# A change to a kernel

A Trainium2 kernel in raw Bass. Each change is traced through the code before it is run; then its result is given, and at the end why.

## The inputs

From the reference program:

~~~python
kernel_name = 'mk_gnn_preln_d4_gnn_r8_2d5fc3'
~~~

The reference program's inputs, by name, type and shape:

~~~text
x: float32 [6250, 64]
src: int32 [200000]
dst: int32 [200000]
edge_attr_32: float32 [200000, 32]
L0_gnn_W1: float32 [64, 64]
L0_gnn_b1: float32 [64]
L0_gnn_W2: float32 [64, 64]
L0_gnn_b2: float32 [64]
L1_gnn_We_k: float32 [64, 1, 64]
L1_gnn_We_b: float32 [1, 64]
L1_gnn_Ws_k: float32 [64, 64]
L1_gnn_Ws_b: float32 [64]
L1_gnn_Wr_k: float32 [64, 1, 64]
L1_gnn_Wr_b: float32 [1, 64]
L1_gnn_Wa_k: float32 [64, 1]
L1_gnn_Wa_b: float32 [1]
L2_gnn_w_self1: float32 [64, 64]
L2_gnn_b_self1: float32 [64]
L2_gnn_w_s2d1: float32 [64, 64]
L2_gnn_b_s2d1: float32 [64]
L2_gnn_w_d2s1: float32 [64, 64]
L2_gnn_b_d2s1: float32 [64]
L2_gnn_w_self2: float32 [64, 64]
L2_gnn_b_self2: float32 [64]
L2_gnn_w_s2d2: float32 [64, 64]
L2_gnn_b_s2d2: float32 [64]
L2_gnn_w_d2s2: float32 [64, 64]
L2_gnn_b_d2s2: float32 [64]
L3_gnn_W1n: float32 [64, 128]
L3_gnn_b1n: float32 [128]
L3_gnn_W2n: float32 [128, 64]
L3_gnn_b2n: float32 [64]
L3_gnn_W1e: float32 [32, 64]
L3_gnn_b1e: float32 [64]
L3_gnn_W2e: float32 [64, 64]
L3_gnn_b2e: float32 [64]
L3_gnn_res_w: float32 [1]
L3_gnn_dp_scale: float32 [1]
L3_gnn_gamma: float32 [64]
L3_gnn_beta: float32 [64]
~~~

## The kernel

This version passes the check below. Parts that the changes do not touch are left out, as marked.

~~~python
from contextlib import ExitStack
import concourse.bass as bass
from concourse import mybir
ALU = mybir.AluOpType
ACT = mybir.ActivationFunctionType
AX_X = mybir.AxisListType.X
F32 = mybir.dt.float32
BF16 = mybir.dt.bfloat16
I32 = mybir.dt.int32
P = 128
N_NODES, D, E_EDGES, DE = 6250, 64, 200000, 32
NT = 49
NP = NT * P
# ... lines 14 to 20 stand in the diff
EP = G * GE
T = G * GT
GH = G // 2
SHIFT = 13
PITCH = 1 << SHIFT
TAG = 0x40000000
LESS = 2048.0
EPS = 1e-5
BIG = 1e30
assert NP >= N_NODES and G % 2 == 0 and GE + NP <= PITCH and LESS > GE
class Steps:
    def __init__(self, eng, sem, base=0, turn=0, per=0):
        self.eng, self.sem, self.base, self.turn, self.per, self.n = eng, sem, base, turn, per, 0
    def did(self, instruction, by=1):
        instruction.then_inc(self.sem, by)
        self.n += by
    def wait(self):
        self.eng.wait_ge(self.sem, self.turn * self.per + self.base + self.n)
    def link(self, instruction):
        self.did(instruction)
        self.wait()
def prefetch_row(dram, row, width):
    return dram.rearrange("(a n) -> a n", a=1)[:, bass.ds(row, width)].to_broadcast([P, width])
def build_program(nc, a, out, dbg):
    top = ExitStack()
    passing = {"scope": ExitStack(), "numbers": []}
    def sem(name, keep=False):
        if keep:
            return top.enter_context(nc.semaphore(name))
        handle = passing["scope"].enter_context(nc.semaphore(name))
        passing["numbers"].append(handle)
        return handle
    def end_phase():
# ... lines 54 to 78 left out
    def keep(name, shape, dt):
        return top.enter_context(nc.sbuf_tensor(name, shape, dt))
    x_sb = keep("x_sb", [P, NT, D], F32)
    y_sb = keep("y_sb", [P, NT, D], F32)
    h_sb = keep("h_sb", [P, NT, D], F32)
    t_sb = keep("t_sb", [P, NT, D], F32)
    h3 = keep("h3", [P, NT, 3 * D], BF16)
# ... lines 86 to 100 left out
    with ExitStack() as c:
        def sb(name, shape, dt):
            return c.enter_context(nc.sbuf_tensor(name, shape, dt))
# ... lines 104 to 113 left out
        with nc.Block() as block:
# ... lines 115 to 135 left out
            def _(act):
                act.wait_ge(vs, 1)
                with act.Fori(0, NT) as i:
                    act.dma_start(adj_rows[bass.ds(i * P, P), 0:NP], zero_b[:]).then_inc(zr, 16)
# ... lines 140 to 162 left out
    with ExitStack() as c:
        def sb(name, shape, dt):
            return c.enter_context(nc.sbuf_tensor(name, shape, dt))
# ... lines 166 to 169 left out
        earlier = sb("earlier", [P, 2 * GE - P], F32)
# ... lines 171 to 181 left out
        with nc.Block() as block:
# ... lines 183 to 206 left out
            def _(dve):
# ... lines 208 to 214 left out
                def turn(i, first):
                    t = Steps(dve, vs1, turn=i, per=5 * 2)
                    for b in range(2):
                        dve.wait_ge(rows[b], i * 16 + 16)
                        for k in range(GT):
                            col = bass.ds((i * 2 + b) * GT + k, 1)
                            w = earlier[:, GE - P - k * P:2 * GE - P - k * P]
                            last = nc.vector.scalar_tensor_tensor(
                                out=junk[:, k, :], in0=key_row[:, b, :].bitcast(F32), scalar=key_c[:, col].bitcast(F32),
                                in1=w, op0=ALU.is_equal, op1=ALU.mult, accum_out=tally[:, b, k:k + 1])
# ... lines 225 to 229 left out
                        t.link(nc.vector.tensor_scalar(slot[:, b, :], key_c[:, bass.ds((i * 2 + b) * GT, GT)], TAG - 1, None,
# ... lines 231 to 239 left out
            def _(pool):
# ... lines 241 to 245 left out
                def turn(i, first):
                    for b in range(2):
# ... lines 248 to 252 left out
                        for k in range(GT):
                            nc.gpsimd.indirect_dma_start(
                                adj_d, bass.IndirectOffsetOnAxis(ap=slot[:, b, k:k + 1], axis=0),
# ... lines 256 to 263 left out
    with ExitStack() as c:
        def sb(name, shape, dt):
            return c.enter_context(nc.sbuf_tensor(name, shape, dt))
        R_IN = 3
        blk = sb("blk", [P, R_IN, NB, BW], BF16)
        blkT = sb("blkT", [P, R_IN, NB, BW], BF16)
        in_part = sb("in_part", [P, NT, NBLK], F32)
        out_part = sb("out_part", [P, NT, NBLK], F32)
        psT = [c.enter_context(nc.psum_tensor(f"psT{j}", [P, BW], BF16)) for j in range(NB)]
# ... lines 273 to 278 left out
        with nc.Block() as block:
            @block.sync
            def _(sp):
                def turn(i, first):
                    for C in range(NBLK):
                        if not (first and C < R_IN):
                            sp.wait_ge(turned, before(C, i) * NB)
                            sp.wait_ge(summed, before(C, i))
                        sp.dma_start(blk[:, C % R_IN], adj_rows[bass.ds(i * BW, BW), C * BW:(C + 1) * BW]
# ... lines 288 to 292 left out
            def _(pe):
                def turn(i, first):
                    for C in range(NBLK):
                        pe.wait_ge(loaded[C % R_IN], i * (16 * uses[C % R_IN]) + 16 * (C // R_IN + 1))
                        for j in range(NB):
                            if not (first and C == 0):
                                pe.wait_ge(moved, i * (NBLK * NB) + ((C - 1) * NB + j + 1))
                            for t in range(NB):
                                mm = nc.tensor.transpose(psT[j][:, t * P:(t + 1) * P],
                                                         blk[:, C % R_IN, t, j * P:(j + 1) * P], identb[:])
                            mm.then_inc(turned, 1)
# ... lines 304 to 307 left out
            def _(act):
                def turn(i, first):
                    for C in range(NBLK):
# ... lines 311 to 313 left out
                        for j in range(NB):
                            act.wait_ge(turned, i * (NBLK * NB) + (C * NB + j + 1))
                            nc.scalar.activation(blkT[:, C % R_IN, j, :], psT[j][:], ACT.Copy,
                                                 accum_out=out_part[:, C * NB + j, bass.ds(i, 1)]).then_inc(moved, 1)
                        act.wait_ge(moved, i * (NBLK * NB) + ((C + 1) * NB))
                        act.dma_start(adjT_d[C * BW:(C + 1) * BW, bass.ds(i * BW, BW)].rearrange("(t p) s -> p t s", p=P),
# ... lines 320 to 326 left out
            def _(dve):
                with dve.Fori(0, NBLK) as i:
                    for C in range(NBLK):
                        dve.wait_ge(loaded[C % R_IN], i * (16 * uses[C % R_IN]) + 16 * (C // R_IN + 1))
                        nc.vector.tensor_reduce(in_part[:, bass.ds(i * NB, NB), C], blk[:, C % R_IN], AX_X,
                                                ALU.add).then_inc(summed, 1)
                dve.wait_ge(summed, NBLK * NBLK)
                dve.wait_ge(moved, NBLK * NBLK * NB)
# ... lines 335 to 337 left out
    with ExitStack() as c:
        def sb(name, shape, dt):
            return c.enter_context(nc.sbuf_tensor(name, shape, dt))
# ... lines 341 to 352 left out
        low = sb("low", [P, NT], F32)
        alive = sb("alive", [P, NT], F32)
        ps_in = c.enter_context(nc.psum_tensor("ps_in", [P, NT], F32))
        ps_tot = c.enter_context(nc.psum_tensor("ps_tot", [P, NT], F32))
        vs, pl, mm_s, rooted = sem("n_dve"), sem("n_pool"), sem("n_pe"), sem("n_root")
        with nc.Block() as block:
# ... lines 359 to 376 left out
            def _(dve):
# ... lines 378 to 390 left out
                s.link(nc.vector.tensor_tensor_scan(cum_t[:], ones[:, 0:NT], tot[:], 0.0, ALU.mult, ALU.add))
# ... lines 392 to 406 left out
                s.link(nc.vector.tensor_scalar(low[:], ei[:, 1, :], float(P - 1), None, ALU.not_equal))
                s.link(nc.vector.tensor_scalar(alive[:], deg_in[:], 0.0, None, ALU.is_gt))
                s.link(nc.vector.tensor_mul(own_end[:], low[:], alive[:]))
# ... lines 410 to 413 left out
    def each(row):
        return row.unsqueeze(2).to_broadcast([P, NT, D])
    def along(vector):
        return vector.unsqueeze(1).to_broadcast([P, NT, D])
    def row_of(name, width=D):
        return a[name].rearrange("(a n) -> a n", a=1).to_broadcast([P, width])
    def split(s):
        for part in range(3):
            src = h_sb if part == 0 else t_sb
            s.link(nc.vector.tensor_copy(h3[:, :, part * D:(part + 1) * D], src[:]))
            if part < 2:
                s.link(nc.vector.tensor_sub(t_sb[:], src[:], h3[:, :, part * D:(part + 1) * D]))
    def norm_phase(tag, scale, with_split):
        with ExitStack() as c:
            mean = c.enter_context(nc.sbuf_tensor(f"mean{tag}", [P, NT], F32))
            var = c.enter_context(nc.sbuf_tensor(f"var{tag}", [P, NT], F32))
            std = c.enter_context(nc.sbuf_tensor(f"std{tag}", [P, NT], F32))
            rstd = c.enter_context(nc.sbuf_tensor(f"rstd{tag}", [P, NT], F32))
            vs, rooted = sem(f"ln_dve{tag}"), sem(f"ln_root{tag}")
            with nc.Block() as block:
                @block.scalar
                def _(act):
                    act.wait_ge(vs, 6)
                    nc.scalar.sqrt(std[:], var[:]).then_inc(rooted, 1)
                @block.vector
                def _(dve):
                    s = Steps(dve, vs)
                    s.link(nc.vector.tensor_reduce(mean[:], x_sb[:], AX_X, ALU.add))
                    s.link(nc.vector.tensor_scalar_mul(mean[:], mean[:], 1.0 / D))
                    s.link(nc.vector.tensor_sub(h_sb[:], x_sb[:], each(mean[:])))
                    s.link(nc.vector.tensor_mul(t_sb[:], h_sb[:], h_sb[:]))
                    s.link(nc.vector.tensor_reduce(var[:], t_sb[:], AX_X, ALU.add))
                    s.link(nc.vector.tensor_scalar(var[:], var[:], 1.0 / D, EPS, ALU.mult, ALU.add))
                    dve.wait_ge(rooted, 1)
                    s.link(nc.vector.reciprocal(rstd[:], std[:]))
                    if scale is not None:
                        s.link(nc.vector.tensor_mul(rstd[:], rstd[:], scale[:]))
                    s.link(nc.vector.tensor_scalar_max(h_sb[:], h_sb[:], 0.0))
                    s.link(nc.vector.tensor_mul(h_sb[:], h_sb[:], each(rstd[:])))
                    if with_split:
                        split(s)
        end_phase()
    sw_load = [sem(f"s_load{q}", keep=True) for q in range(4)]
    sw_used, sw_high, sw_low, sw_made, sw_taken, sw_w, sw_chain = (
        sem(n, keep=True) for n in ("s_used", "s_high", "s_low", "s_made", "s_taken", "s_weights", "s_chain"))
    sweeps = [0]
    def sweep(matrix, weight, scale, accumulate):
        n = sweeps[0]
        sweeps[0] += 1
        RING = 4
        uses = [len(range(q, NBLK, RING)) for q in range(RING)]
# ... lines 465 to 479 stand in the diff
            with nc.Block() as block:
                @block.sync
                def _(sp):
                    sp.dma_start(w2[0:D, :], a[weight]).then_inc(sw_w, 16)
                    sp.dma_start(w2[D:P, :], a[weight]).then_inc(sw_w, 16)
                    def turn(i, first):
                        for kb in range(NBLK):
                            if not (first and kb < RING):
                                sp.wait_ge(sw_used, before(kb, i))
                            sp.dma_start(ring[:, kb % RING], matrix[kb * BW:(kb + 1) * BW, bass.ds(i * BW, BW)]
                                         .rearrange("(t p) s -> p t s", p=P)).then_inc(sw_load[kb % RING], 16)
                    turn(0, True)
                    with sp.Fori(1, NBLK) as i:
                        turn(i, False)
                @block.tensor
                def _(pe):
                    pe.wait_ge(sw_w, 32 * (n + 1))
                    with pe.Fori(0, NBLK) as i:
                        pe.wait_ge(sw_high, i + (tb + 1))
                        pe.wait_ge(sw_low, i + (tb + 1))
                        for kb in range(NBLK):
                            q = kb % RING
# ... lines 502 to 521 stand in the diff
                    if n == 0:
# ... lines 523 to 529 stand in the diff
                        dve.sem_inc(sw_high, 1)
# ... lines 531 to 546 stand in the diff
            ld, vs = sem(f"bias_load{tag}"), sem(f"bias_dve{tag}")
            with nc.Block() as block:
                @block.sync
                def _(sp):
                    for r, name in enumerate(biases):
                        sp.dma_start(rows[:, r, :], row_of(name)).then_inc(ld, 16)
                @block.vector
                def _(dve):
                    dve.wait_ge(ld, 16 * len(biases))
                    work(Steps(dve, vs), rows)
        end_phase()
    norm_phase("0", norm_out, True)
    sweep(adjT_d, "L0_gnn_W1", norm_in, False)
    def between(s, rows):
        s.link(nc.vector.tensor_add(h_sb[:], y_sb[:], along(rows[:, 0, :])))
        s.link(nc.vector.tensor_scalar_max(h_sb[:], h_sb[:], 0.0))
        s.link(nc.vector.tensor_mul(h_sb[:], h_sb[:], each(norm_out[:])))
        split(s)
    bias_phase("0a", ["L0_gnn_b1"], None, between)
    sweep(adjT_d, "L0_gnn_W2", norm_in, False)
    def close0(s, rows):
        s.link(nc.vector.tensor_add(x_sb[:], x_sb[:], y_sb[:]))
        s.link(nc.vector.tensor_add(x_sb[:], x_sb[:], along(rows[:, 0, :])))
    bias_phase("0b", ["L0_gnn_b2"], None, close0)
    if dbg and dbg["stop"] == "L0":
        return finish_debug(nc, top, sem, dbg, {"x": x_sb[:]})
    def node_product(tag, width, fill, local=(), stores=(), hidden=False, prepare=None, extra_bias=None, factor=None):
        per_bank = min(NB, 512 // width)
        banks = -(-NB // per_bank)
        with ExitStack() as c:
            def sb(name, shape, dt=F32):
                return c.enter_context(nc.sbuf_tensor(name + tag, shape, dt))
            wid = P if hidden else width
            wcat = sb("wcat", [D + 1, wid])
            hst = sb("hst", [P, NB, D])
            hT = sb("hT", [D + 1, BW])
            stage = sb("stage", [P, NB, width])
            ps_x = c.enter_context(nc.psum_tensor("ps_x" + tag, [D, 2, 512], F32))
            ps_m = c.enter_context(nc.psum_tensor("ps_m" + tag, [P, banks, 512], F32))
            if hidden:
# ... lines 587 to 594 stand in the diff
            hid_made, hid_out, hid_act, prep, chain = (
                sem(f"{n}{tag}") for n in ("np_hid", "np_hidout", "np_hidact", "np_prep", "np_chain"))
            extra = prepare(c) if prepare else None
            loads = [0]
            with nc.Block() as block:
                @block.sync
                def _(sp):
                    loads[0] = 16 * fill(sp, wcat, wl, extra)
                    if hidden:
                        sp.dma_start(w2n[:], a["L3_gnn_W2n"]).then_inc(wl, 16)
                        sp.dma_start(b2n[:], row_of("L3_gnn_b2n")).then_inc(wl, 16)
                        sp.dma_start(dps[:], row_of("L3_gnn_dp_scale", 1)).then_inc(wl, 16)
                        loads[0] += 48
                    def turn(i):
                        sp.wait_ge(taken, i + 1)
                        for cols, rows in stores:
                            sp.dma_start(rows[bass.ds(i * BW, BW), :].rearrange("(t p) d -> p t d", p=P),
                                         stage[:, :, cols]).then_inc(stored, 16)
                    if stores:
                        with sp.Fori(0, NBLK) as i:
                            turn(i)
                        sp.wait_ge(stored, 16 * len(stores) * NBLK)
                @block.tensor
                def _(pe):
                    pe.wait_ge(wl, loads[0])
                    if extra is not None:
                        extra["pe"](pe, prep)
                    def turn(i, first):
                        pe.wait_ge(copied, i + 1)
                        pe.nop(nofuse=True)
                        for j in range(NB):
                            tr = nc.tensor.transpose(ps_x[:, j // 4, (j % 4) * P:(j % 4 + 1) * P], hst[:, j, :], ident[:])
                        tr.then_inc(turned, 1)
                        pe.wait_ge(moved, i * 2 + 2)
# ... lines 629 to 644 stand in the diff
                        mm.then_inc(made, 1)
                    turn(0, True)
                    with pe.Fori(1, NBLK) as i:
                        turn(i, False)
                @block.scalar
                def _(act):
                    def turn(i, first):
                        act.wait_ge(turned, i + 1)
                        if not first:
                            act.wait_ge(made, i)
                        nc.scalar.copy(hT[0:D, 0:512], ps_x[:, 0, :]).then_inc(moved, 1)
# ... lines 656 to 662 stand in the diff
                @block.vector
                def _(dve):
                    nc.vector.memset(hT[D:D + 1, :], 1.0).then_inc(prep, 1)
                    if extra is not None:
                        extra["dve"](dve, prep, wl, loads[0])
                    else:
                        dve.sem_inc(prep, 1)
                    dve.wait_ge(wl, loads[0])
                    def turn(i, first):
                        nodes = bass.ds(i * NB, NB)
                        if not first:
# ... lines 674 to 682 stand in the diff
                        ct = Steps(dve, chain, turn=i, per=banks + (2 if hidden else 0))
                        for b in range(banks):
                            w = min(per_bank, NB - b * per_bank)
                            ct.did(nc.vector.tensor_copy(
                                stage[:, b * per_bank:b * per_bank + w, :],
                                ps_m[:, b, 0:w * width].rearrange("p (j f) -> p j f", j=w)))
                        ct.wait()
                        if hidden:
                            ct.link(nc.vector.tensor_add(stage[:], stage[:], b2n[:].unsqueeze(1).to_broadcast([P, NB, D])))
                            ct.link(nc.vector.tensor_scalar(stage[:], stage[:], dps[:, 0:1], None, ALU.mult))
                        for cols, keep_in in local:
                            nc.vector.tensor_copy(keep_in[:, nodes, :], stage[:, :, cols]).then_inc(sw_chain, 1)
                        dve.nop(nofuse=True)
                        dve.sem_inc(taken, 1)
                    turn(0, True)
                    with dve.Fori(1, NBLK) as i:
                        turn(i, False)
        end_phase()
    def dst_rows(g):
        return dstf_d[1:EP + 1].rearrange("(a n) -> a n", a=1)[:, bass.ds(g * GE, GE)].to_broadcast([P, GE])
    def part_rows(table, g):
        return table[bass.ds(g * GE, GE), :].rearrange("(p k) d -> p (k d)", p=P)
    def collect(tag, finish):
        with ExitStack() as c:
            def sb(name, shape, dt=F32):
                return c.enter_context(nc.sbuf_tensor(name + tag, shape, dt))
            last_row = sb("last_row", [P, 2, GT * D])
            iota_i = sb("iota_i", [P, P], I32)
            iota_f = sb("iota_f", [P, P])
            shifted = sb("shifted", [P, NT, 2 * GT])
            node0 = sb("node0", [P, NT])
            node0_i = sb("node0_i", [P, NT], I32)
            hot = sb("hot", [P, 2, 2 * GT, P])
            ps_c = c.enter_context(nc.psum_tensor("ps_c" + tag, [P, 2, 512], F32))
# ... lines 717 to 719 left out
            with nc.Block() as block:
# ... lines 721 to 726 left out
                def _(pool):
                    nc.gpsimd.iota(iota_i[:], pattern=[[1, P]], base=0, channel_multiplier=0).then_inc(pl, 1)
                    nc.gpsimd.iota(node0_i[:], pattern=[[P, NT]], base=0, channel_multiplier=0).then_inc(pl, 1)
                    for t in range(NT):
                        nc.gpsimd.indirect_dma_start(y_sb[:, t, :], None, part_d,
                                                     bass.IndirectOffsetOnAxis(ap=end_row[:, t:t + 1], axis=0)).then_inc(got, 16)
                @block.tensor
                def _(pe):
                    pe.wait_ge(ld, 32)
                    def node_tile(t2, i, first):
# ... lines 737 to 739 left out
                        for q in range(2 * GT):
                            mm = nc.tensor.matmul(ps_c[:, t2, 0:D], hot[0:GH, t2, q, :],
                                                  last_row[0:GH, q // GT, (q % GT) * D:(q % GT + 1) * D],
                                                  start=q == 0, stop=q == 2 * GT - 1)
                        mm.then_inc(picked, 1)
# ... lines 745 to 751 left out
                def _(dve):
# ... lines 753 to 756 left out
                    s.link(nc.vector.tensor_sub(
                        shifted[0:GH], last_id[0:GH].rearrange("p h k -> p (h k)").unsqueeze(1).to_broadcast([GH, NT, 2 * GT]),
                        node0[0:GH, :].unsqueeze(2).to_broadcast([GH, NT, 2 * GT])))
                    dve.wait_ge(got, 16 * NT)
                    s.link(nc.vector.tensor_mul(y_sb[:], y_sb[:], each(own_end[:])))
                    def node_tile(t2, i, first):
                        if not first:
                            dve.wait_ge(picked, i - 1)
                        one = iota_f[0:GH, :].unsqueeze(1).to_broadcast([GH, 2 * GT, P])
                        at = shifted[0:GH, bass.ds(i, 1), :].rearrange("p a q -> p (a q)").unsqueeze(2) \
                            .to_broadcast([GH, 2 * GT, P])
                        nc.vector.tensor_tensor(hot[0:GH, t2], one, at, ALU.is_equal).then_inc(hots, 1)
                    def take(t2, i):
                        dve.wait_ge(picked, i + 1)
                        node = y_sb[:, bass.ds(i, 1), :].rearrange("p a d -> p (a d)")
# ... lines 772 to 786 left out
    def l1_prepare(c):
        weT = c.enter_context(nc.sbuf_tensor("weT", [D, D + 1], F32))
        ws = c.enter_context(nc.sbuf_tensor("ws", [D, D], F32))
        wsb = c.enter_context(nc.sbuf_tensor("wsb", [D + 1, D], F32))
        ps_w = c.enter_context(nc.psum_tensor("ps_w", [D + 1, D], F32))
# ... lines 792 to 794 left out
        def dve(eng, prep, wl, loads):
            eng.wait_ge(wl, loads)
            eng.wait_ge(fused, 1)
            nc.vector.tensor_copy(both["wcat"][:, 0:D], ps_w[:]).then_inc(fused, 1)
            eng.wait_ge(fused, 2)
            nc.vector.tensor_add(both["wcat"][D:D + 1, 0:D], both["wcat"][D:D + 1, 0:D], wsb[D:D + 1, :]).then_inc(prep, 1)
        both = {"pe": pe, "dve": dve, "weT": weT, "ws": ws, "wsb": wsb}
        return both
    def l1_fill(sp, wcat, wl, extra):
        extra["wcat"] = wcat
        for dst, src in ((wcat[0:D, D:2 * D], a["L1_gnn_We_k"].rearrange("f h d -> f (h d)")),
                         (wcat[D:D + 1, D:2 * D], a["L1_gnn_We_b"]),
                         (wcat[0:D, 2 * D:3 * D], a["L1_gnn_Wr_k"].rearrange("f h d -> f (h d)")),
                         (wcat[D:D + 1, 2 * D:3 * D], a["L1_gnn_Wr_b"]),
# ... lines 809 to 813 left out
    node_product("n1", 3 * D, l1_fill, local=[(slice(2 * D, 3 * D), y_sb)],
                 stores=[(slice(0, 2 * D), send_d), (slice(2 * D, 3 * D), recv_d)], prepare=l1_prepare)
    with ExitStack() as c:
        tile_first = c.enter_context(nc.sbuf_tensor("tile_first", [P, 2, GT, D], F32))
        put, got, wrote = sem("z_put", keep=True), sem("z_got", keep=True), sem("z_wrote")
        with nc.Block() as block:
            @block.gpsimd
            def _(pool):
                for h in range(2):
                    for k in range(GT):
                        nc.gpsimd.indirect_dma_start(
                            tile_first[0:GH, h, k, :], None, recv_d,
                            bass.IndirectOffsetOnAxis(ap=first_id[0:GH, h, k:k + 1], axis=0)).then_inc(got, 16)
                for t in range(NT):
                    nc.gpsimd.indirect_dma_start(recvz_d, bass.IndirectOffsetOnAxis(ap=start_row[:, t:t + 1], axis=0),
                                                 y_sb[:, t, :], None).then_inc(put, 16)
# ... lines 830 to 839 left out
    logit = logit_scope.enter_context(nc.sbuf_tensor("logit", [P, T], F32))
    with ExitStack() as c:
        def sb(name, shape, dt=F32):
            return c.enter_context(nc.sbuf_tensor(name, shape, dt))
# ... lines 844 to 847 left out
        same = sb("same", [P, 2, GT, P])
# ... lines 849 to 857 left out
        two = sb("two", [P, 1])
        ps_r = c.enter_context(nc.psum_tensor("ps_r", [P, 2, 512], F32))
# ... lines 860 to 866 left out
        with nc.Block() as block:
            @block.sync
            def _(sp):
                sp.dma_start(wa[:], a["L1_gnn_Wa_k"].rearrange("m o -> o m").to_broadcast([P, D])).then_inc(wl, 16)
# ... lines 871 to 882 left out
            def _(pool):
                def turn(i, first):
                    for b in range(2):
# ... lines 886 to 892 left out
                        for k in range(GT):
                            nc.gpsimd.indirect_dma_start(
                                sent[:, b, k, :], None, send_d,
                                bass.IndirectOffsetOnAxis(ap=idx[:, b, k:k + 1], axis=0)).then_inc(gathered[b], 16)
# ... lines 897 to 900 left out
            def _(pe):
                def turn(i, first):
                    for b in range(2):
# ... lines 904 to 907 left out
                        for k in range(GT):
                            mm = nc.tensor.matmul(ps_r[:, b, k * D:(k + 1) * D], same[:, b, k, :],
                                                  zrow[:, b, k * D:(k + 1) * D], start=True, stop=True)
                        mm.then_inc(spread, 1)
# ... lines 912 to 915 left out
            def _(act):
                nc.scalar.preload_act_table_set("natural_log_exp_and_others")
                act.wait_ge(dened, 1)
                def turn(i, first):
                    for b in range(2):
# ... lines 921 to 923 left out
                        nc.scalar.copy(pack[:, b, :].rearrange("p (k d) -> p k d", d=D), sent[:, b, :, D:2 * D]) \
                            .then_inc(packed, 1)
                        act.wait_ge(packed, i * 2 + (b + 1))
                        act.dma_start(emb_d[bass.ds(i * 2 + b, 1)].rearrange("a p f -> p (a f)"), pack[:, b, :]) \
# ... lines 928 to 933 left out
                        nc.scalar.activation(den[:, b, :], den[:, b, :], ACT.Exp, scale=-1.0).then_inc(inverted, 1)
# ... lines 935 to 940 left out
            def _(dve):
# ... lines 942 to 945 left out
                def front(i, b, first, last):
# ... lines 947 to 950 left out
                    nc.vector.tensor_tensor(
                        same[:, b], drow[:, b, :].rearrange("p (k e) -> p k e", k=GT),
                        dst_c[:, bass.ds(g * GT, GT)].unsqueeze(2).to_broadcast([P, GT, P]),
# ... lines 954 to 959 left out
                    if not last:
                        nc.vector.tensor_copy(idx[:, b, :], src_c[:, bass.ds(g * GT + 2 * GT, GT)]).then_inc(fetched, 1)
                    dve.wait_ge(summed, i * 2 + (b + 1))
                    nc.vector.tensor_scalar_min(xc[:, b, :], xs[:, b, :], 20.0).then_inc(bent, 1)
                def middle(i, b):
                    dve.wait_ge(exped, i * 2 + (b + 1))
                    m = Steps(dve, mids, turn=i, per=4, base=2 * b)
                    m.link(nc.vector.scalar_tensor_tensor(out=tt[:, b, :], in0=u[:, b, :], scalar=2.0, in1=u[:, b, :],
                                                          op0=ALU.add, op1=ALU.mult))
                    m.did(nc.vector.tensor_mul(qq[:, b, :], tt[:, b, :], xs[:, b, :]))
                def back(i, b):
# ... lines 971 to 973 left out
                    ct.link(nc.vector.scalar_tensor_tensor(out=tt[:, b, :], in0=tt[:, b, :], scalar=2.0, in1=den[:, b, :],
                                                           op0=ALU.add, op1=ALU.mult))
                    ct.link(nc.vector.scalar_tensor_tensor(out=tt[:, b, :], in0=tt[:, b, :], scalar=2.0, in1=den[:, b, :],
                                                           op0=ALU.subtract, op1=ALU.mult))
                    ct.link(nc.vector.tensor_mul(qq[:, b, :], qq[:, b, :], tt[:, b, :]))
                    q3 = qq[:, b, :].rearrange("p (k d) -> p k d", d=D)
                    ct.link(nc.vector.tensor_mul(q3, q3, wa[:].unsqueeze(1).to_broadcast([P, GT, D])))
                    nc.vector.tensor_reduce(logit[:, bass.ds((i * 2 + b) * GT, GT)], q3, AX_X, ALU.add).then_inc(tted, 1)
# ... lines 982 to 995 left out
                nc.vector.tensor_scalar(logit[:], logit[:], -1.0, wab[:, 0:1], ALU.mult, ALU.add).then_inc(dened, 1)
# ... lines 997 to 1005 left out
    with ExitStack() as c:
        def sb(name, shape, dt=F32):
            return c.enter_context(nc.sbuf_tensor(name, shape, dt))
        turn_s = sb("turn_s", [P, NTB, P])
        ps_t = [c.enter_context(nc.psum_tensor(f"ps_t{q}", [P, P], F32)) for q in range(2)]
# ... lines 1011 to 1017 left out
        one = sb("one", [1, 1])
        ps_g = c.enter_context(nc.psum_tensor("ps_g", [1, 2, P], F32))
        ps_c1 = c.enter_context(nc.psum_tensor("ps_c1", [P, 1], F32))
# ... lines 1021 to 1026 left out
        with nc.Block() as block:
# ... lines 1028 to 1063 left out
            def _(act):
                for c0 in range(NTB):
                    act.wait_ge(turned, c0 + 1)
                    w = tile_block(c0)
                    nc.scalar.copy(turn_s[0:w, c0, :], ps_t[c0 % 2][0:w, :]).then_inc(moved, 1)
                act.wait_ge(ex, 1)
                nc.scalar.activation(expo[:], lin[:], ACT.Exp).then_inc(ex, 1)
                for c0 in range(NTB):
                    w = tile_block(c0)
                    act.wait_ge(turned, NTB + c0 + 1)
                    nc.scalar.copy(logit[:, c0 * P:c0 * P + w], ps_t[c0 % 2][:, 0:w]).then_inc(back_t, 1)
            @block.vector
            def _(dve):
# ... lines 1077 to 1081 left out
                s.did(nc.vector.tensor_scalar(gap[:], cont[:], -1.0, BIG, ALU.add, ALU.mult))
                s.link(nc.vector.tensor_scalar(is_end[:], nxt[:], -1.0, 1.0, ALU.mult, ALU.add))
# ... lines 1084 to 1102 left out
                scan(1, segmax, nxt, ends_v, 0.0, ALU.mult, ALU.add, True)
# ... lines 1104 to 1106 left out
                scan(2, run, cont, expo, 0.0, ALU.mult, ALU.add, False)
                s.link(nc.vector.tensor_mul(ends_v[:], run[:], is_end[:]))
                scan(3, segmax, nxt, ends_v, 0.0, ALU.mult, ALU.add, True)
# ... lines 1110 to 1118 left out
    with ExitStack() as c:
        def sb(name, shape, dt=F32):
            return c.enter_context(nc.sbuf_tensor(name, shape, dt))
        drow = sb("w_drow", [P, RB, GE])
        emb = sb("w_emb", [P, RB, GT * D])
        same = sb("w_same", [P, RB, GT, P])
        part = sb("w_part", [P, RB, GT * D])
        ps_p = c.enter_context(nc.psum_tensor("ps_p", [P, RB, 512], F32))
# ... lines 1127 to 1133 left out
        with nc.Block() as block:
            @block.sync
            def _(sp):
                def turn(i, first):
                    for b in range(RB):
# ... lines 1139 to 1142 left out
                        sp.dma_start(emb[:, b, :], emb_d[bass.ds(g, 1)].rearrange("a p f -> p (a f)")).then_inc(loaded[b], 16)
                turns(sp, turn)
            @block.vector
            def _(dve):
                def turn(i, first):
                    for b in range(RB):
# ... lines 1149 to 1151 left out
                        for k in range(GT):
                            col = bass.ds((i * RB + b) * GT + k, 1)
                            last = nc.vector.tensor_scalar(same[:, b, k, :], drow[:, b, k * P:(k + 1) * P], dst_c[:, col],
                                                           logit[:, col], ALU.is_equal, ALU.mult)
# ... lines 1156 to 1158 left out
            def _(pe):
                def turn(i, first):
                    for b in range(RB):
# ... lines 1162 to 1164 left out
                        for k in range(GT):
                            mm = nc.tensor.matmul(ps_p[:, b, k * D:(k + 1) * D], same[:, b, k, :], emb[:, b, k * D:(k + 1) * D],
                                                  start=True, stop=True)
                        mm.then_inc(summed, 1)
                turns(pe, turn)
            @block.scalar
            def _(act):
                def turn(i, first):
                    for b in range(RB):
# ... lines 1174 to 1176 left out
                        nc.scalar.copy(part[:, b, :], ps_p[:, b, :]).then_inc(moved, 1)
# ... lines 1178 to 1184 left out
    def close1(s):
        s.link(nc.vector.tensor_add(x_sb[:], x_sb[:], y_sb[:]))
# ... lines 1187 to 1189 left out
    def sage_fill(n):
        def fill(sp, wcat, wl, extra):
            sp.dma_start(wcat[0:D, :], a[f"L2_gnn_w_self{n}"]).then_inc(wl, 16)
            sp.dma_start(wcat[D:D + 1, :], a[f"L2_gnn_b_self{n}"].rearrange("(a n) -> a n", a=1)).then_inc(wl, 16)
            return 2
        return fill
    def sage(n):
        node_product(f"s{n}", D, sage_fill(n), local=[(slice(0, D), y_sb)])
        sweep(adjT_d, f"L2_gnn_w_s2d{n}", half_in, True)
        sweep(adj_rows, f"L2_gnn_w_d2s{n}", half_out, True)
    def half_biases(s, rows):
        s.link(nc.vector.tensor_add(rows[:, 0, :], rows[:, 0, :], rows[:, 1, :]))
        s.link(nc.vector.tensor_scalar_mul(rows[:, 0, :], rows[:, 0, :], 0.5))
        s.link(nc.vector.tensor_add(y_sb[:], y_sb[:], along(rows[:, 0, :])))
    def between2(s, rows):
        half_biases(s, rows)
        s.link(nc.vector.tensor_scalar_max(h_sb[:], y_sb[:], 0.0))
        split(s)
    def close2(s, rows):
        half_biases(s, rows)
        s.link(nc.vector.tensor_add(x_sb[:], x_sb[:], y_sb[:]))
# ... lines 1211 to 1218 left out
    def hidden_fill(sp, wcat, wl, extra):
        sp.dma_start(wcat[0:D, :], a["L3_gnn_W1n"]).then_inc(wl, 16)
        sp.dma_start(wcat[D:D + 1, :], a["L3_gnn_b1n"].rearrange("(a n) -> a n", a=1)).then_inc(wl, 16)
        return 2
    node_product("n3", D, hidden_fill, stores=[(slice(0, D), xt_d)], hidden=True)
    with ExitStack() as c:
        def sb(name, shape, dt=F32):
            return c.enter_context(nc.sbuf_tensor(name, shape, dt))
# ... lines 1227 to 1231 left out
        w2 = sb("g_w2", [P, D])
        b2 = sb("g_b2", [1, GT, D])
        one_r = sb("g_one", [1, P])
        hid = sb("g_hid", [P, 2, GE])
        same = sb("g_same", [P, RB, GT, P])
        msg = sb("g_msg", [P, RB, GT * D])
        part = sb("g_part", [P, RB, GT * D])
        ps_1 = c.enter_context(nc.psum_tensor("ps_1", [P, 2, 2, 512], F32))
        ps_e = c.enter_context(nc.psum_tensor("ps_e", [P, 2, 512], F32))
        ps_p = c.enter_context(nc.psum_tensor("ps_p3", [P, 2, 512], F32))
# ... lines 1242 to 1246 left out
        with nc.Block() as block:
            @block.sync
            def _(sp):
                row = lambda n: a[n].rearrange("(a n) -> a n", a=1)
                for half in range(2):
                    sp.dma_start(w1[0:DE, half * D:(half + 1) * D], a["L3_gnn_W1e"]).then_inc(wl, 16)
                    sp.dma_start(w1[DE:DE + 1, half * D:(half + 1) * D], row("L3_gnn_b1e")).then_inc(wl, 16)
                    sp.dma_start(w2[half * D:(half + 1) * D, :], a["L3_gnn_W2e"]).then_inc(wl, 16)
                for k in range(GT):
                    sp.dma_start(b2[:, k, :], row("L3_gnn_b2e")).then_inc(wl, 16)
                def turn(i, first):
                    for b in range(RB):
# ... lines 1259 to 1262 left out
                        sp.dma_start(attr[0:DE, b, :], a["attr_T"][:, bass.ds(g * GE, GE)]).then_inc(loaded[b], 16)
# ... lines 1264 to 1266 left out
            def _(pool):
                def turn(i, first):
                    for b in range(RB):
# ... lines 1270 to 1274 left out
                        for k in range(GT):
                            nc.gpsimd.indirect_dma_start(
                                xg[:, b, k, :], None, xt_d,
                                bass.IndirectOffsetOnAxis(ap=idx[:, b, k:k + 1], axis=0)).then_inc(gathered[b], 16)
                turns(pool, turn)
            @block.tensor
            def _(pe):
                pe.wait_ge(prep, 5)
                def turn(i, first):
                    for b in range(RB):
# ... lines 1285 to 1288 left out
                        for half in range(2):
                            mm = nc.tensor.matmul(ps_1[:, b % 2, half, :], w1[:], attr[:, b, half * 512:(half + 1) * 512],
                                                  start=True, stop=True)
                        mm.then_inc(h1, 1)
# ... lines 1293 to 1296 left out
                        for k in range(GT):
                            mm = nc.tensor.matmul(ps_e[:, b % 2, k * D:(k + 1) * D], hid[:, b % 2, k * P:(k + 1) * P], w2[:],
                                                  start=False, stop=k == GT - 1)
                        mm.then_inc(gates, 1)
                        if not (first and b == 0):
                            sums(i if b else i - 1, (b - 1) % RB, first and b <= 2)
                def sums(i, b, first):
# ... lines 1304 to 1307 left out
                    for k in range(GT):
                        mm = nc.tensor.matmul(ps_p[:, b % 2, k * D:(k + 1) * D], same[:, b, k, :], msg[:, b, k * D:(k + 1) * D],
                                              start=True, stop=True)
                    mm.then_inc(summed, 1)
# ... lines 1312 to 1314 left out
            def _(act):
                def store(i, b, first):
# ... lines 1317 to 1319 left out
                    nc.scalar.copy(part[:, b, :], ps_p[:, b % 2, :]).then_inc(moved, 1)
                    act.wait_ge(moved, i * RB + (b + 1))
                    act.dma_start(part_rows(part_d, i * RB + b), part[:, b, :]).then_inc(stored[b], 16)
                def turn(i, first, second=False):
                    for b in range(RB):
# ... lines 1325 to 1327 left out
                        nc.scalar.activation(hid[:, b % 2, :], ps_1[:, b % 2].rearrange("p a n -> p (a n)"), ACT.Relu) \
# ... lines 1329 to 1341 left out
            def _(dve):
# ... lines 1343 to 1346 left out
                nc.vector.tensor_scalar_mul(w2[D:P, :], w2[D:P, :], -0.1).then_inc(prep, 1)
# ... lines 1348 to 1350 left out
                def turn(i, first, last=False):
                    for b in range(RB):
# ... lines 1353 to 1356 left out
                        nc.vector.tensor_tensor(
                            same[:, b], drow[:, b, :].rearrange("p (k e) -> p k e", k=GT),
                            dst_c[:, bass.ds(g * GT, GT)].unsqueeze(2).to_broadcast([P, GT, P]),
# ... lines 1360 to 1362 left out
                        if not last:
                            nc.vector.tensor_copy(idx[:, b, :], src_c[:, bass.ds((g + RB) * GT, GT)]).then_inc(fetched, 1)
# ... lines 1365 to 1371 left out
    with ExitStack() as c:
        rows = c.enter_context(nc.sbuf_tensor("rows3", [P, 2, D], F32))
        res = c.enter_context(nc.sbuf_tensor("res3", [P, 1], F32))
        mean, var, std, rstd = (c.enter_context(nc.sbuf_tensor(n, [P, NT], F32)) for n in ("mean4", "var4", "std4", "rstd4"))
# ... lines 1376 to 1383 left out
        def close3(s):
            s.link(nc.vector.scalar_tensor_tensor(out=h_sb[:].rearrange("p t d -> p (t d)"),
                                                  in0=y_sb[:].rearrange("p t d -> p (t d)"), scalar=res[:, 0:1],
                                                  in1=h_sb[:].rearrange("p t d -> p (t d)"), op0=ALU.mult, op1=ALU.add))
# ... lines 1388 to 1392 left out
            s.link(nc.vector.tensor_scalar(var[:], var[:], 1.0 / D, EPS, ALU.mult, ALU.add))
# ... lines 1394 to 1465 left out
~~~

## The check

Each version is built for the chip and then run in the instruction-level simulator with its race detector on. The run must end, and the outputs must be finite and agree with the reference within bounds. A version can fail by a data race, a semaphore race, a deadlock, NaN or inf, wrong values, a read of memory that it has not written, or a refusal by the build. The simulator fills memory that was never written with NaN and refuses most reads of bytes that still belong to an earlier tile.

## Change 1, to the kernel above

~~~diff
--- before.py
+++ after.py
@@ -14,7 +14,7 @@
 NB = 7
 NBLK = NT // NB
 BW = NB * P
-HW = BW // 2
+SPLIT = (4 * P, (NB - 4) * P)
 GT = 8
 GE = GT * P
 G = -(-E_EDGES // GE)
@@ -465,15 +465,13 @@
         tb = n * NBLK
         with ExitStack() as c:
             ring = c.enter_context(nc.sbuf_tensor(f"ring{n}", [P, RING, NB, BW], BF16))
-            high = c.enter_context(nc.sbuf_tensor(f"high{n}", [P, 2, HW], F32))
-            low = c.enter_context(nc.sbuf_tensor(f"low{n}", [D, 2, HW], F32))
+            high = c.enter_context(nc.sbuf_tensor(f"high{n}", [P, BW], F32))
+            low = c.enter_context(nc.sbuf_tensor(f"low{n}", [P, SPLIT[0]], F32))
             w2 = c.enter_context(nc.sbuf_tensor(f"w2_{n}", [P, D], F32))
             tmp = c.enter_context(nc.sbuf_tensor(f"swt{n}", [P, NB, D], F32))
             ps_h = c.enter_context(nc.psum_tensor(f"ps_h{n}", [P, 2, 512], F32))
-            ps_l = c.enter_context(nc.psum_tensor(f"ps_l{n}", [P, 2, 512], F32))
-            ps_y = c.enter_context(nc.psum_tensor(f"ps_y{n}", [P, NB, D], F32))
-            hv = high[:].rearrange("p a b -> p (a b)")
-            lv = low[:].rearrange("p a b -> p (a b)")
+            ps_l = c.enter_context(nc.psum_tensor(f"ps_l{n}", [P, 512], F32))
+            ps_y = c.enter_context(nc.psum_tensor(f"ps_y{n}", [P, 2, 512], F32))
             def before(kb, i):
                 held = kb - RING if kb >= RING else max(range(kb % RING, NBLK, RING)) - NBLK
                 return i * NBLK + (tb * NBLK + held + 1)
@@ -502,20 +500,22 @@
                             pe.wait_ge(sw_load[q], i * (16 * uses[q]) + 16 * (tb * uses[q] + kb // RING + 1))
                             for t in range(NB):
                                 k = kb * NB + t
-                                for half in range(2):
-                                    cols = ring[:, q, t, half * HW:(half + 1) * HW]
-                                    nc.tensor.matmul(ps_h[:, half, 0:HW], h3[:, k, 0:P], cols, start=k == 0, stop=k == NT - 1)
-                                for half in range(2):
-                                    cols = ring[:, q, t, half * HW:(half + 1) * HW]
-                                    mm = nc.tensor.matmul(ps_l[0:D, half, 0:HW], h3[:, k, P:P + D], cols, start=k == 0,
-                                                          stop=k == NT - 1)
+                                moving = [ring[:, q, t, h * SPLIT[0]:h * SPLIT[0] + SPLIT[h]] for h in range(2)]
+                                for h in range(2):
+                                    nc.tensor.matmul(ps_h[:, h, 0:SPLIT[h]], h3[:, k, 0:P], moving[h], start=k == 0, stop=k == NT - 1)
+                                for h in range(2):
+                                    mm = nc.tensor.matmul(ps_l[h * D:(h + 1) * D, 0:SPLIT[h]], h3[:, k, P:P + D], moving[h],
+                                                          start=k == 0, stop=k == NT - 1)
                             mm.then_inc(sw_used, 1)
                         pe.wait_ge(sw_high, i + (tb + 2))
                         pe.wait_ge(sw_low, i + (tb + 2))
                         pe.wait_ge(sw_taken, i + (tb + 1))
                         for j in range(NB):
-                            nc.tensor.matmul(ps_y[:, j, :], hv[:, j * P:(j + 1) * P], w2[:], start=True, stop=False)
-                            mm = nc.tensor.matmul(ps_y[:, j, :], lv[:, j * P:(j + 1) * P], w2[0:D, :], start=False, stop=True)
+                            h, col = j // 4, (j % 4) * P
+                            y = ps_y[:, h, (j % 4) * D:(j % 4 + 1) * D]
+                            nc.tensor.matmul(y, high[:, j * P:(j + 1) * P], w2[:], start=True, stop=False)
+                            mm = nc.tensor.matmul(y, low[h * D:(h + 1) * D, col:col + P], w2[h * D:(h + 1) * D, :],
+                                                  start=False, stop=True)
                         mm.then_inc(sw_made, 1)
                 @block.scalar
                 def _(act):
@@ -523,7 +523,8 @@
                         act.sem_inc(sw_low, 1)
                     with act.Fori(0, NBLK) as i:
                         act.wait_ge(sw_used, i * NBLK + (tb * NBLK + NBLK))
-                        nc.scalar.copy(low[:], ps_l[0:D, :, 0:HW]).then_inc(sw_low, 1)
+                        nc.scalar.copy(low[0:D, :], ps_l[0:D, :])
+                        nc.scalar.copy(low[D:P, 0:SPLIT[1]], ps_l[D:P, 0:SPLIT[1]]).then_inc(sw_low, 1)
                 @block.vector
                 def _(dve):
                     if n == 0:
@@ -531,16 +532,21 @@
                         dve.sem_inc(sw_taken, 1)
                     with dve.Fori(0, NBLK) as i:
                         dve.wait_ge(sw_used, i * NBLK + (tb * NBLK + NBLK))
-                        nc.vector.tensor_copy(high[:], ps_h[:, :, 0:HW]).then_inc(sw_high, 1)
+                        nc.vector.tensor_copy(high[:, 0:SPLIT[0]], ps_h[:, 0, :])
+                        nc.vector.tensor_copy(high[:, SPLIT[0]:BW], ps_h[:, 1, 0:SPLIT[1]]).then_inc(sw_high, 1)
                         dve.wait_ge(sw_made, i + (tb + 1))
-                        nodes = bass.ds(i * NB, NB)
-                        sc = scale[:, nodes].unsqueeze(2).to_broadcast([P, NB, D])
+                        for h in range(2):
+                            tiles = SPLIT[h] // P
+                            nodes = bass.ds(i * NB + 4 * h, tiles)
+                            sc = scale[:, nodes].unsqueeze(2).to_broadcast([P, tiles, D])
+                            y = ps_y[:, h, 0:tiles * D].rearrange("p (t d) -> p t d", d=D)
+                            into = tmp[:, 4 * h:4 * h + tiles, :] if accumulate else y_sb[:, nodes, :]
+                            ins = nc.vector.tensor_mul(into, y, sc)
+                        ins.then_inc(sw_taken, 1)
                         if accumulate:
-                            nc.vector.tensor_mul(tmp[:], ps_y[:], sc).then_inc(sw_taken, 1)
                             dve.wait_ge(sw_taken, i + (tb + 2))
+                            nodes = bass.ds(i * NB, NB)
                             nc.vector.tensor_add(y_sb[:, nodes, :], y_sb[:, nodes, :], tmp[:]).then_inc(sw_chain, 1)
-                        else:
-                            nc.vector.tensor_mul(y_sb[:, nodes, :], ps_y[:], sc).then_inc(sw_taken, 1)
     def bias_phase(tag, biases, factors, work):
         with ExitStack() as c:
             rows = c.enter_context(nc.sbuf_tensor(f"rows{tag}", [P, len(biases), D], F32))
@@ -587,8 +593,8 @@
                 w2n = sb("w2n", [P, D])
                 b2n = sb("b2n", [P, D])
                 dps = sb("dps", [P, 1])
-                hid = sb("hid", [P, 2, HW])
-                act_h = sb("act_h", [P, 2, HW])
+                hid = sb("hid", [P, 2, 512])
+                act_h = sb("act_h", [P, BW])
                 ps_hid = c.enter_context(nc.psum_tensor("ps_hid" + tag, [P, 2, 512], F32))
             copied, turned, moved, made, taken, stored, wl = (
                 sem(f"{n}{tag}") for n in ("np_copied", "np_turned", "np_moved", "np_made", "np_taken", "np_stored", "np_w"))
@@ -629,16 +635,16 @@
                         pe.wait_ge(prep, 2)
                         if hidden:
                             for half in range(2):
-                                mm = nc.tensor.matmul(ps_hid[:, half, 0:HW], wcat[:], hT[:, half * HW:(half + 1) * HW],
-                                                      start=True, stop=True)
+                                mm = nc.tensor.matmul(ps_hid[:, half, 0:SPLIT[half]], wcat[:],
+                                                      hT[:, half * 512:half * 512 + SPLIT[half]], start=True, stop=True)
                             mm.then_inc(hid_made, 1)
-                            pe.wait_ge(hid_act, i + 1)
+                            pe.wait_ge(hid_act, i * 2 + 2)
                         if not first:
                             pe.wait_ge(taken, i)
                         for j in range(NB):
                             dst = ps_m[:, j // per_bank, (j % per_bank) * width:(j % per_bank + 1) * width]
                             if hidden:
-                                lhs, rhs = act_h[:].rearrange("p a b -> p (a b)")[:, j * P:(j + 1) * P], w2n[:]
+                                lhs, rhs = act_h[:, j * P:(j + 1) * P], w2n[:]
                             else:
                                 lhs, rhs = hT[:, j * P:(j + 1) * P], wcat[:]
                             mm = nc.tensor.matmul(dst, lhs, rhs, start=True, stop=True)
@@ -656,7 +662,9 @@
                         nc.scalar.copy(hT[0:D, 512:BW], ps_x[:, 1, 0:BW - 512]).then_inc(moved, 1)
                         if hidden:
                             act.wait_ge(hid_made, i + 1)
-                            nc.scalar.copy(hid[:], ps_hid[:, :, 0:HW]).then_inc(hid_out, 1)
+                            for half in range(2):
+                                nc.scalar.activation(hid[:, half, 0:SPLIT[half]], ps_hid[:, half, 0:SPLIT[half]], ACT.Copy,
+                                                     scale=0.1).then_inc(hid_out, 1)
                     turn(0, True)
                     with act.Fori(1, NBLK) as i:
                         turn(i, False)
@@ -674,9 +682,11 @@
                             dve.wait_ge(turned, i)
                         nc.vector.tensor_copy(hst[:], h_sb[:, nodes, :]).then_inc(copied, 1)
                         if hidden:
-                            dve.wait_ge(hid_out, i + 1)
-                            nc.vector.scalar_tensor_tensor(out=act_h[:], in0=hid[:], scalar=0.1, in1=hid[:], op0=ALU.mult,
-                                                           op1=ALU.max).then_inc(hid_act, 1)
+                            dve.wait_ge(hid_out, i * 2 + 2)
+                            for half in range(2):
+                                nc.vector.tensor_tensor(act_h[:, half * 512:half * 512 + SPLIT[half]],
+                                                        ps_hid[:, half, 0:SPLIT[half]], hid[:, half, 0:SPLIT[half]],
+                                                        ALU.max).then_inc(hid_act, 1)
                         dve.wait_ge(made, i + 1)
                         if stores and not first:
                             dve.wait_ge(stored, i * (16 * len(stores)))
~~~

### Trace

**Step 1. Inventory, in diff order.**
- Constants: `HW` goes, and `SPLIT = (4 * P, (NB - 4) * P)` = (512, 384) arrives.
- Sweep buffers: `high` is [128, 896], `low` is [128, 512], `ps_l` is one bank, and `ps_y` is two banks.
- Sweep PE: moving halves of 512 and 384 columns, `ps_l` rows 0-63 for h=0 and 64-127 for h=1, and low products on rows `h*D`.
- Sweep ACT: two copies with one `sw_low` increment.
- Sweep DVE: two copies with one `sw_high`, then two `tensor_mul` with one `sw_taken`.
- `node_product`: `hid` [128,2,512], `act_h` [128,896]. PE uses SPLIT widths and waits for `hid_act` at `i*2+2`. ACT writes a scaled copy per half, and DVE takes a max per half.

**Step 2. Do the split indices cover the data?** For h=0 the moving slice is 0:512, and for h=1 it is 512:896, which equals BW. `high[:, 0:512]` comes from bank 0 and `high[:, 512:896]` from bank 1 columns 0:384. Tile j reads `high[:, j*128:(j+1)*128]`, and j=6 ends at 896. Low for j=3 reads rows 0-63, columns 384:512. Low for j=4 reads rows 64-127, columns 0:128, and j=6 reads 256:384. ACT writes `low[0:D, :]` in 0:512 and `low[D:P, 0:384]`. Nothing unwritten is read; `low[D:P, 384:512]` has no reader.

**Step 3. Do two open groups in `ps_l` destroy each other?** At k=0 the h=0 matmul with `start` writes partitions 0-63, quadrants 0 and 1. The h=1 matmul then starts on partitions 64-127, quadrants 2 and 3. The Trainium skill's PSUM page says that a first matmul clears bits over the bank only in the quadrants it writes. The second start therefore leaves the first group's bits alone. At k=1 to k=48 both add in their own quadrants. Their stationary operand has 64 columns, and output partition 64 is a legal column tile. The same page allows different column tiles to write disjoint partitions of one bank at the same time.

**Step 4. `ps_y` groups and row tiles.** For j=0 high starts over bank 0, and low with `start=False` adds to columns 0:64, whose bits high has just set. For j=1 the start clears all bank bits but no data, and j=0 is finished. Tile j=4 moves to bank 1, columns 0:64.

Do different row tiles meet in one bank? Low for j=0..3 is on rows 0-63 and writes only bank 0. Low for j=4..6 is on rows 64-127 and writes only bank 1. The full-height high product shares array rows with each. So the 0-row and 64-row tiles never share a bank, which is the case the skill warns of. A full-height product beside a 64-row one at row 64 in one bank is a newer pairing than before. They overlap in array rows, and matmuls start and complete in program order according to the TensorE page.

Operands: `low[64:128]` and `w2[64:128]` both start at partition 64, a legal row position. `w2[D:P, :]` is loaded from the same weight, and `pe.wait_ge(sw_w, 32 * (n + 1))` covers both loads.

**Step 5. Semaphores of the sweep, n=0, tb=0.** The initial increments give `sw_high`, `sw_low` and `sw_taken` the value 1. Turn i=0: PE passes at 1 and issues 49 k-tiles; `sw_used` reaches 7. ACT and DVE wait for 7 and copy, and high and low become 2. PE waits for 2 and `sw_taken` 1, then makes `sw_made` 1. DVE waits for 1, and the second mul gives `sw_taken` 2. Turn 3: PE begins at 4 and later waits for 5, 5 and `sw_taken` 4, all reached. Turn 6 leaves 8, and sweep n=1 with tb=7 begins by waiting for 8. Counts agree.

Does one increment cover two instructions? Only the second copy carries `.then_inc(sw_low, 1)`. ACT and DVE queues are strict FIFO with a pipeline flush between DVE operations, so the second completes after the first. The printed edge kernel likewise keeps only `last` or the final `mm` of a loop for signalling; the DVE signal line is left out. For `tmp`, `dve.wait_ge(sw_taken, i + (tb + 2))` precedes the add, and it rests on the same order.

**Step 6. Overwrites in the sweep.** May ACT rewrite `low` while PE reads it? Turn i+1's ACT wait needs the last `sw_used` of that turn, from a matmul issued after turn i's `ps_y` products. These reads are complete by then. `high` is covered the same way. May PE restart `ps_h` or `ps_l` during a copy? `pe.wait_ge(sw_high, i + (tb + 1))` and its low twin forbid it. While DVE reads `ps_y`, PE may write `ps_h` and `ps_l`, which lie in other banks. ACT reads `ps_l` while DVE reads `ps_h`, again separate.

**Step 7. Shapes on DVE.** h=0: nodes 7i..7i+3, `ps_y` 256 columns as [4,64], `tmp` 0:4. h=1: nodes 7i+4..7i+6, 192 columns, `tmp` 4:7. At i=6 the last node is 48. Each mul has one PSUM input, the other being `scale` in SBUF. The add resets `nodes` to the full seven, matching `tmp`.

**Step 8. Hidden path.** PE fills `ps_hid` bank 0 with 512 columns and bank 1 with 384, then raises `hid_made`. ACT writes 0.1·x per half, `hid_out` 1 and 2. DVE waits for `i*2+2` = 2, so both ACT reads of the banks have ended before DVE reads them; no bank is shared in time. max(x, 0.1x) equals the old leaky formula. `hid_act` reaches 2 and PE's wait is 2. Middle turn i=3: both waits are 8. Last i=6: 14.

Next turn's write to `ps_hid` follows PE's own `hid_act` wait, which covers the DVE reads and, through `hid_out`, ACT's. `hid` is rewritten only after the next `hid_made`, hence also after those reads. `act_h` is rewritten after `hid_out` of the next turn, whose matmuls follow the old `act_h` products on PE. The max takes one PSUM input and one SBUF input at partition 0, which is legal.

**Step 9. Space and names.** Sweep PSUM: 2+1+2 = 5 banks, as before. Hidden node: 2+1+2 = 5. SBUF falls by 1536 bytes in the sweep and grows by 512 in the hidden node, which is small. `HW` has no remaining use in printed lines; left-out lines cannot be checked.

**Step 10. Weighing.** No fault was found. The riskiest new access is the row-64 low product accumulating into `ps_y` bank 1 after a full-height product. It is closed by `y = ps_y[:, h, ...]`, which gives each row tile its own bank, and by matmul program order. Next is the shared `ps_l` bank, closed by the `h * D:(h + 1) * D` quadrant split. The forecast is that the version passes.

Verdict before the run: it passes the check (chance of passing: 85 in 100).

### Result

The version passed the check.

## Why change 1 passed

A near version failed with a data race:

~~~text
PsumBankConflict: PSUM bank conflict (core 0): PE WRITE(ps_y0) and the earlier PE WRITE(ps_y0) both use PSUM bank 3, partitions 0-31, and nothing orders them: the earlier instruction is PE instruction #2607 and engine PE is only synchronized with PE instructions through #2599. PSUM collision: two Tensor Engine matmuls from different row tiles (stationary operands at SBUF partitions 0 and 64, tiling mode 64x128) write the same PSUM bank quadrant (partitions 0-127 and 0-127) without ordering. The PE array runs different row tiles of one tiling mode concurrently; on trn2 this is NRT error 1004 (PSUM_COLLISION) at 4 or more fp32 columns per matmul and silently wrong sums at 1-2 columns.
[cut]
~~~

From that version to this one:

~~~diff
--- before.py
+++ after.py
@@ -472,5 +472,5 @@
             ps_h = c.enter_context(nc.psum_tensor(f"ps_h{n}", [P, 2, 512], F32))
             ps_l = c.enter_context(nc.psum_tensor(f"ps_l{n}", [P, 512], F32))
-            ps_y = c.enter_context(nc.psum_tensor(f"ps_y{n}", [P, NB, D], F32))
+            ps_y = c.enter_context(nc.psum_tensor(f"ps_y{n}", [P, 2, 512], F32))
             def before(kb, i):
                 held = kb - RING if kb >= RING else max(range(kb % RING, NBLK, RING)) - NBLK
@@ -513,6 +513,7 @@
                         for j in range(NB):
                             h, col = j // 4, (j % 4) * P
-                            nc.tensor.matmul(ps_y[:, j, :], high[:, j * P:(j + 1) * P], w2[:], start=True, stop=False)
-                            mm = nc.tensor.matmul(ps_y[:, j, :], low[h * D:(h + 1) * D, col:col + P], w2[h * D:(h + 1) * D, :],
+                            y = ps_y[:, h, (j % 4) * D:(j % 4 + 1) * D]
+                            nc.tensor.matmul(y, high[:, j * P:(j + 1) * P], w2[:], start=True, stop=False)
+                            mm = nc.tensor.matmul(y, low[h * D:(h + 1) * D, col:col + P], w2[h * D:(h + 1) * D, :],
                                                   start=False, stop=True)
                         mm.then_inc(sw_made, 1)
@@ -535,12 +536,16 @@
                         nc.vector.tensor_copy(high[:, SPLIT[0]:BW], ps_h[:, 1, 0:SPLIT[1]]).then_inc(sw_high, 1)
                         dve.wait_ge(sw_made, i + (tb + 1))
-                        nodes = bass.ds(i * NB, NB)
-                        sc = scale[:, nodes].unsqueeze(2).to_broadcast([P, NB, D])
+                        for h in range(2):
+                            tiles = SPLIT[h] // P
+                            nodes = bass.ds(i * NB + 4 * h, tiles)
+                            sc = scale[:, nodes].unsqueeze(2).to_broadcast([P, tiles, D])
+                            y = ps_y[:, h, 0:tiles * D].rearrange("p (t d) -> p t d", d=D)
+                            into = tmp[:, 4 * h:4 * h + tiles, :] if accumulate else y_sb[:, nodes, :]
+                            ins = nc.vector.tensor_mul(into, y, sc)
+                        ins.then_inc(sw_taken, 1)
                         if accumulate:
-                            nc.vector.tensor_mul(tmp[:], ps_y[:], sc).then_inc(sw_taken, 1)
                             dve.wait_ge(sw_taken, i + (tb + 2))
+                            nodes = bass.ds(i * NB, NB)
                             nc.vector.tensor_add(y_sb[:, nodes, :], y_sb[:, nodes, :], tmp[:]).then_inc(sw_chain, 1)
-                        else:
-                            nc.vector.tensor_mul(y_sb[:, nodes, :], ps_y[:], sc).then_inc(sw_taken, 1)
     def bias_phase(tag, biases, factors, work):
         with ExitStack() as c:
~~~

The easiest place to break is the low product in the sweep. Its stationary operand `low[h * D:(h + 1) * D, col:col + P]` starts at partition 0 for j=0..3 and at 64 for j=4..6, so it uses two row tiles.

The near version sent both to `ps_y[:, j, :]` in a `[P, NB, D]` tensor of 7*64*4 = 1792 bytes, one bank. The message reports two matmuls with "stationary operands at SBUF partitions 0 and 64", mode 64x128, writing bank 3 unordered. They are likely the low products of j=3 and j=4. Instruction #2607 fits, as the eighth product after the synchronized #2599. The full-height product of j=4 between them did not order them for the checker.

Here `y = ps_y[:, h, (j % 4) * D:(j % 4 + 1) * D]` with `[P, 2, 512]` gives each row tile its own 2 KiB bank, on every turn. The DVE side follows with one `tensor_mul` per bank.

The deciding rule is in the message, and the Trainium skill's PSUM page has it too: different row tiles of one tiling mode may not write one bank quadrant concurrently. The skill's TensorE page says matmuls start and complete in program order, yet the message does not accept that order here.

The shared `ps_l` bank differs: both its products contract 128 rows and write separate quadrants.

The trace in hindsight. The forecast was right. Step 4 decided it: rows 0-63 write only bank 0, rows 64-127 only bank 1. Step 10 also leans on "matmul program order"; the near run shows that the bank split, not that order, separates the two row tiles. The pass settles, for the checker, the full-height product beside a row-64 product in bank 1, the `ps_l` quadrant split, and the single increments after two copies or muls. Step 5's claim that the flush makes the first copy complete is an inference, since the skill says the flush is no visibility fence; the simulator pass does not settle that on a chip. Step 5 also touched a left-out signal line, and Step 9 could not check left-out uses of `HW`.

To carry over. When a matmul operand is moved to another start partition so that a loop uses two row tiles of less than full height in one tiling mode, check that their outputs lie in different PSUM banks or quadrants, or that a wait or an explicit drain orders them; issue order on the Tensor Engine was not accepted as ordering between them.
